# A change to a kernel

A Trainium2 kernel in raw Bass. Each change is traced through the code before it is run; then its result is given, and at the end why.

## The inputs

From the reference program:

~~~python
kernel_name = 'mk_conv_preact_d2_conv_nhwc128_r4_1607e8'
~~~

The reference program's inputs, by name, type and shape:

~~~text
x: float32 [1, 96, 96, 32]
L0_conv_mask: float32 [1, 96, 96]
L0_conv_ln_gamma: float32 [32]
L0_conv_ln_beta: float32 [32]
L0_conv_w_bias: float32 [4, 32]
L0_conv_wq: float32 [4, 32, 32]
L0_conv_wk: float32 [4, 32, 32]
L0_conv_wv: float32 [4, 32, 32]
L0_conv_wg: float32 [4, 32, 32]
L0_conv_bg: float32 [4, 32]
L0_conv_wo: float32 [32, 128]
L0_conv_bo: float32 [32]
L1_conv_mask: float32 [1, 96, 96]
L1_conv_ln_in_w: float32 [32]
L1_conv_ln_in_b: float32 [32]
L1_conv_a_g_w: float32 [32, 32]
L1_conv_a_g_b: float32 [32]
L1_conv_a_p_w: float32 [32, 32]
L1_conv_a_p_b: float32 [32]
L1_conv_b_g_w: float32 [32, 32]
L1_conv_b_g_b: float32 [32]
L1_conv_b_p_w: float32 [32, 32]
L1_conv_b_p_b: float32 [32]
L1_conv_g_w: float32 [32, 32]
L1_conv_g_b: float32 [32]
L1_conv_ln_out_w: float32 [32]
L1_conv_ln_out_b: float32 [32]
L1_conv_z_w: float32 [32, 32]
L1_conv_z_b: float32 [32]
~~~

## The kernel

This version passes the check below. Parts that the changes do not touch are left out, as marked.

~~~python
from contextlib import ExitStack
import concourse.bass as bass
from concourse import mybir
N = 96
C = 32
H = 4
HD = H * C
COPIES = 4
P = 128
TOKENS = N * N
GROUP = 4
BLOCKS = N // GROUP
GN = GROUP * N
CHUNKS = 4
CB = BLOCKS // CHUNKS
BODY = 8
PAIRS = N // 2
SLOTS = 3
U_SLOTS = 3
GATES = 3
VALUES = 2
PW = (GATES + VALUES) * C
BANK = 512
QUADS = BLOCKS // 4
TRIO = 3
SETS = BLOCKS // TRIO
MASKED = 3
TRI_BANKS = C // GROUP
FIRST_STACK = 4
POOL_QUADS = 2
PIECES = ((2, 3), (4, 5), (0, 1))
EPS = 1e-5
INF = 1e9
def triangle_kernel(nc, x, mask0, gamma0, beta0, w_bias, wq, wk, wv, wg, bg, wo, bo,
# ... lines 35 to 38 left out
    ALU = mybir.AluOpType
    ACT = mybir.ActivationFunctionType
    AX = mybir.AxisListType
    ctx = ExitStack()
    with ctx:
        def sb(name, shape, dt=f32):
            return ctx.enter_context(nc.sbuf_tensor(name, shape, dt))
        def sem(name):
            return ctx.enter_context(nc.semaphore(name))
        maps = sb("maps", [N, 3, BLOCKS, GROUP, C])
        xt = maps[:, 0]
        res = sb("res", [N, BLOCKS, GROUP, C])
        work = maps[:, 1]
        square = maps[:, 2]
        gate_sb = sb("gate_sb", [N, BLOCKS, GROUP, C])
        x_stack = sb("x_stack", [P, GROUP, BLOCKS, N], f32r)
        ident = sb("ident", [P, P])
# ... lines 56 to 70 left out
        wz_in = sb("wz_in", [C, C])
        bg_col = sb("bg_col", [HD, 1])
        bg_half = sb("bg_half", [HD, 1])
        bo_row = sb("bo_row", [N, C])
        norm_in = sb("norm_in", [6, C])
        norm_wide = sb("norm_wide", [6, C, GROUP])
        gb = sb("gb", [P, 6])
# ... lines 78 to 92 left out
        wo_t = sb("wo_t", [HD, C])
# ... lines 94 to 98 left out
        stat = sb("stat", [P, QUADS + 6])
# ... lines 100 to 112 left out
        o_sb = sb("o_sb", [HD, 2, GROUP, N])
        w_wide2 = g_sb.rearrange("p s f n -> p (s f n)")[0:C, 0:C * GROUP].rearrange("p (c f) -> p c f", f=GROUP)
        SHARED = max(3 * BLOCKS * N, 2 * C * N + BLOCKS * N)
        shared = sb("shared", [P, SHARED])
        x_t = shared[:, 0:BLOCKS * N].rearrange("p (b j) -> p b j", j=N)
        raw_t = x_t
        centered_t = shared[:, BLOCKS * N:2 * BLOCKS * N].rearrange("p (b j) -> p b j", j=N)
        squares_t = shared[:, 2 * BLOCKS * N:3 * BLOCKS * N].rearrange("p (b j) -> p b j", j=N)
        x_parts = shared[:, BLOCKS * N:3 * BLOCKS * N].rearrange("p (t b j) -> p t b j", t=2, j=N)
# ... lines 122 to 124 left out
        def by_blocks(v):
            return v.rearrange("j b f c -> j (b f c)").rearrange("j (b c f) -> j b c f", c=C, f=GROUP)
        def by_layer(v, layer):
            return v.rearrange("j b f c -> j b c f") if layer else by_blocks(v)
# ... lines 129 to 156 left out
        psum = ctx.enter_context(nc.psum_tensor("psum", [P, 8 * BANK], f32))
        banks = [psum[:, n * BANK:(n + 1) * BANK] for n in range(8)]
        bank_ug = banks[0]
        bank_o = banks[1]
# ... lines 161 to 164 left out
        x_loaded = [sem(f"x_loaded{f}") for f in range(GROUP)]
        mask_loaded = sem("mask_loaded")
        weights_loaded = sem("weights_loaded")
# ... lines 168 to 181 left out
        rows_split = sem("rows_split")
        mask_split = sem("mask_split")
        mask_spread = sem("mask_spread")
        biased = sem("biased")
        stacks_made = sem("stacks_made")
        raw_transposed = sem("raw_transposed")
        raw_copied = sem("raw_copied")
        chan_total = sem("chan_total")
        chan_mm = sem("chan_mm")
        mean_ready = sem("mean_ready")
        chan_centered = sem("chan_centered")
# ... lines 193 to 244 left out
        y_added = sem("y_added")
# ... lines 246 to 255 left out
        stored = sem("stored")
        def row(v):
            return v.rearrange("(o c) -> o c", o=1)
        def need(eng, s, value):
            if value > 0:
                eng.wait_ge(s, value)
        tri_weights = [a_g_w, b_g_w, g_w, a_p_w]
        tri_biases = [a_g_b, b_g_b, g_b, a_p_b, b_p_b, z_b]
        norm_rows = [gamma0, beta0, ln_in_w, ln_in_b, ln_out_w, ln_out_b]
        T_BEHIND, PV_BEHIND = 2, 3
        U_EARLY = 3
        U_BEFORE = 5
        O_AFTER, Y_AFTER = 4, 6
        STEPS = 2 * (BLOCKS - 1) + Y_AFTER + 1
        def live(k):
            return 0 <= k < PAIRS
        def uses(g):
            return g // 2 + 1
        BIAS_AFTER = 3
        RAW_EARLY = 4
        def raw_bank(q, layer):
            return (q + 4 * layer) % 8
        Z_AFTER = 5
        W_ALL = 3 * HD + H + 6 + C
        CONSTS = 4
        STAGED = 5
        ZEROED = 3
        WEIGHT_DMAS = 16 * (8 + len(norm_rows))
        WEIGHT2_DMAS = 16 * (3 + len(tri_weights) + len(tri_biases))
        def projection_bank(n, f):
            return banks[GROUP * (n % 2) + f]
        def projections(n, at):
            first = GROUP * (n % 2)
            outs = psum[0:N, first * BANK:(first + GROUP) * BANK].rearrange("p (f x) -> p f x", f=GROUP)[:, :, 0:TRIO * PW]
            return outs.rearrange("p f (b c) -> p f b c", b=TRIO)[:, :, :, at]
        def trio(n):
            return slice(TRIO * n, TRIO * n + TRIO)
        def z_bank(q):
            return banks[4 + q] if q < 4 else banks[q - 2]
        def store(eng, f, quads):
            at = slice(4 * quads[0], 4 * quads[-1] + 4)
            eng.dma_start(out[0, f * BLOCKS:(f + 1) * BLOCKS][at].rearrange("b j c -> j b c"),
                          square[:, at, f, :]).then_inc(stored, 16)
        inverse = tok[:, 3].rearrange("j b f -> j (b f)").rearrange("j (f b) -> j b f", f=GROUP)
        def scale_gates(eng, q):
            at = slice(4 * q, 4 * q + 4)
            return eng.tensor_tensor(gate_sb[:, at], gate_sb[:, at], inverse[:, at].unsqueeze(3).to_broadcast([N, 4, GROUP, C]),
                                     ALU.mult)
        def add_residual(eng, q):
            at = slice(4 * q, 4 * q + 4)
            return eng.tensor_tensor(square[:, at], square[:, at], res[:, at], ALU.add)
# ... lines 307 to 321 left out
            def stack(at, blocks, done):
                for k in range(COPIES):
                    sp.dma_start(x_stack[k:P:COPIES, :, at:at + blocks, :].bitcast(f32).rearrange("c f b j -> c f (b j)"),
                                 x_parts[:, k % 2, at:at + blocks, :].rearrange("p b j -> p (b j)")).then_inc(done, 16)
# ... lines 326 to 332 left out
            def stage(g):
                p = g % 2
                sp.dma_start(bias_lo[N:N + 2, p].bitcast(f32),
                             mask_flat[:, g:g + 1, :].to_broadcast([2 * GROUP, H, N])).then_inc(staged[p], 16)
                for t, split_done in enumerate((u_hi, u_lo)):
                    sp.wait_ge(split_done, g + 1)
                    for k in (2 * t, 2 * t + 1):
                        sp.dma_start(
                            u_st[k:P:COPIES, p].bitcast(f32).rearrange("c h f k -> c h (f k)"),
                            u_split[:, g % U_SLOTS, t].bitcast(f32)).then_inc(staged[p], 16)
# ... lines 343 to 365 left out
        def _(pool):
# ... lines 367 to 370 left out
            pool.wait_ge(mask_loaded, 16)
            pool.tensor_scalar(mask_v[:, :], mask_in[:, :], -1.0, INF, ALU.add, ALU.mult).then_inc(mask_split, 1)
            pool.wait_ge(mask_split, 1)
            pool.tensor_copy(mask_parts[:, 0].bitcast(f32r), mask_v[:, :]).then_inc(mask_split, 1)
# ... lines 375 to 380 left out
            for n, at in enumerate(zeros):
                pool.memset(at, 0.0).then_inc(zeroed, 1)
                pool.wait_ge(zeroed, n + 1)
            pool.wait_ge(weights_loaded, WEIGHT_DMAS)
            for to, w in ((wk_wide, wk_in.rearrange("d h c -> d (h c)")), (wv_wide, wv_in[:, :]), (wg_wide, wg_in[:, :])):
                rows, columns = w.shape
                pool.tensor_copy(to.rearrange("p (c k) -> p c k", k=COPIES),
                                 w.unsqueeze(2).to_broadcast([rows, columns, COPIES])).then_inc(copied_fourfold, 1)
            for f in range(GROUP):
                pool.wait_ge(x_loaded[f], 16)
            for n in range(CHUNKS):
                rows = slice(n * CB, (n + 1) * CB)
                pool.tensor_tensor(res[:, rows], xt[:, rows], bo_row[:, None, None, :].to_broadcast([N, CB, GROUP, C]),
                                   ALU.add).then_inc(biased, 1)
            def step_pool(k):
                if live(k - 1):
                    at = probs[:, (k - 1) % SLOTS]
                    rows = slice(2 * (k - 1) % BODY, 2 * (k - 1) % BODY + 2)
                    pool.wait_ge(rden_ready, k)
                    pool.tensor_tensor(at, at, rden[:, rows, :].unsqueeze(3).to_broadcast([N, 2, H, N]),
                                       ALU.mult).then_inc(probs_ready, 1)
                g = (k + U_BEFORE) // 2
                if k % 2 and U_EARLY <= g < BLOCKS:
                    pool.wait_ge(u_copied, g - U_EARLY + 1)
                    pool.wait_ge(staged[(g - U_SLOTS) % 2], 16 * STAGED * uses(g - U_SLOTS))
                    pool.tensor_copy(u_split[:, g % U_SLOTS, 0], u_full[:, :]).then_inc(u_hi, 1)
                    pool.wait_ge(u_hi, g + 1)
                    pool.tensor_tensor(u_split[:, g % U_SLOTS, 1], u_full[:, :], u_split[:, g % U_SLOTS, 0].bitcast(f32),
                                       ALU.subtract).then_inc(u_lo, 1)
# ... lines 410 to 420 left out
            def add_squares():
                for n in range(1, TRI_BANKS - 1):
                    pool.wait_ge(tri_squared, n + 1)
                    need(pool, squares_added, n - 1)
                    pool.tensor_tensor(square_parts, squares[:, 0] if n == 1 else square_parts, squares[:, n],
                                       ALU.add).then_inc(squares_added, 1)
            def finish_quads():
                pool.wait_ge(root_inverted, 1)
                for q in range(POOL_QUADS + 1, QUADS):
                    scale_gates(pool, q).then_inc(gates_scaled, 1)
                for q in range(POOL_QUADS):
                    pool.wait_ge(scaled_more, q + 1)
                    add_residual(pool, q).then_inc(out_more, 1)
# ... lines 434 to 436 left out
        def _(act):
            act.dma_start(mask_in[:, :], mask0[0]).then_inc(mask_loaded, 16)
            act.dma_start(wq_in[:, :, :], wq.rearrange("h d c -> d h c")).then_inc(weights_loaded, 16)
            act.dma_start(wk_in[:, :, :], wk.rearrange("h d c -> d h c")).then_inc(weights_loaded, 16)
            act.dma_start(wv_in[:, :], wv.rearrange("h d c -> (h d) c")).then_inc(weights_loaded, 16)
            act.dma_start(wg_in[:, :], wg.rearrange("h d c -> (h d) c")).then_inc(weights_loaded, 16)
            act.dma_start(wb_in[:, :], w_bias).then_inc(weights_loaded, 16)
            act.dma_start(wo_in[:, :], wo).then_inc(weights_loaded, 16)
            act.dma_start(bg_col[:, :], bg.rearrange("h (d o) -> (h d) o", o=1)).then_inc(weights_loaded, 16)
            act.dma_start(bo_row[:, :], row(bo).to_broadcast([N, C])).then_inc(weights_loaded, 16)
            def raw_copy(q, layer):
                act.wait_ge(raw_transposed, QUADS * layer + q + 1)
                act.activation(raw_t[:, 4 * q:4 * q + 4].rearrange("p b j -> p (b j)"),
                               banks[raw_bank(q, layer)][:, 0:GN], ACT.Copy,
                               accum_out=stat[:, q:q + 1]).then_inc(raw_copied, 1)
            def load_table(n, function):
                act.activation(table[:, n:n + 1], ident[0:1, 0:1], function)
            def norm_front(layer):
                for q in range(layer and RAW_EARLY, QUADS):
                    raw_copy(q, layer)
                if not layer:
                    first_weights()
                act.wait_ge(mean_ready, layer + 1)
                act.activation(squares_t, raw_t, ACT.Square, bias=stat[:, QUADS + 1:QUADS + 2],
                               accum_out=stat[:, QUADS + 2:QUADS + 3]).then_inc(chan_squared, 1)
                if not layer:
                    first_copies()
                act.wait_ge(var_ready, 2 * layer + 1)
                act.activation(stat[:, QUADS + 4:QUADS + 5], stat[:, QUADS + 3:QUADS + 4],
                               ACT.Sqrt).then_inc(root_ready, 1)
                for q in range(QUADS):
                    act.wait_ge(d_done, QUADS * layer + q + 1)
                    act.activation(work[:, 4 * q:4 * q + 4].rearrange("j b f c -> j (b f c)"),
                                   banks[q][0:N, :], ACT.Square).then_inc(d_squared, 1)
                    if not layer and q < GROUP:
                        second_diagonals(q)
                if layer:
                    act.wait_ge(z_prep_mm, 1)
                    act.activation(z_centered, bank_w[:, 0:HD], ACT.Copy)
                    act.activation(z_const, bank_w[0:N, HD:2 * HD], ACT.Copy).then_inc(z_prep_copied, 1)
                act.wait_ge(var_ready, 2 * layer + 2)
                act.activation(tok[:, 2], tok[:, 1], ACT.Sqrt).then_inc(root_ready, 1)
            def first_weights():
                act.wait_ge(weights_loaded, WEIGHT_DMAS)
                act.activation(wq_in[:, :, :], wq_in[:, :, :], ACT.Copy, scale=float(C) ** -0.5).then_inc(wq_scaled, 1)
                act.activation(w_wide[0:H], wb_in[:, :].unsqueeze(2).to_broadcast([H, C, GROUP]), ACT.Copy)
                act.activation(norm_wide[:, :, :], norm_in[:, :].unsqueeze(2).to_broadcast([6, C, GROUP]),
                               ACT.Copy).then_inc(widened, 1)
            def first_copies():
                act.wait_ge(prep_mm, 1)
                act.activation(w_all[:, :], bank_w[:, 0:W_ALL], ACT.Copy).then_inc(prep_copied, 1)
                act.wait_ge(weights2_loaded, WEIGHT2_DMAS)
                act.activation(w_wide2, wz_in[:, :].unsqueeze(2).to_broadcast([C, C, GROUP]),
                               ACT.Copy).then_inc(widened, 1)
            def second_diagonals(f):
                of = members[:, f:f + 1]
                act.wait_ge(prep2_mm, 1)
                act.activation(tri_z[:, f, :], bank_w[:, 0:C], ACT.Copy, scale=of)
                if f == GROUP - 1:
                    act.activation(mask1_t[:, :], bank_w[0:N, C:C + N], ACT.Copy).then_inc(prep2_copied, 1)
# ... lines 497 to 509 left out
            for b in range(QUADS + BIAS_AFTER):
# ... lines 511 to 514 left out
                if b >= BIAS_AFTER:
                    q = b - BIAS_AFTER
                    act.wait_ge(bias_mm, q + 1)
                    act.activation(bias_t[:, 4 * q:4 * q + 4, :].rearrange("p b j -> p (b j)"),
                                   banks[q][0:GROUP * H, 0:GN], ACT.Copy).then_inc(bias_copied, 1)
            def high_part(g):
                act.wait_ge(u_done, g + 1)
                act.activation(u_split[:, g, 0], bank_ug[:, 0:GN], ACT.Copy).then_inc(u_hi, 1)
            def step_act(k):
                if live(k):
# ... lines 525 to 532 left out
                if k % 2 == 0 and 0 <= k // 2 - 1 < BLOCKS:
                    gate_of(k // 2 - 1, (k // 2 - 1) % 2)
                for q in (2 * (k - PAIRS), 2 * (k - PAIRS) + 1):
                    if 0 <= q < RAW_EARLY:
                        raw_copy(q, 1)
            def gate_of(g, p):
                act.wait_ge(g_done, g + 1)
                act.activation(g_sb[:, p].rearrange("p i q -> p (i q)"), bank_ug[:, 0:GN], ACT.Tanh,
                               scale=0.5, bias=bg_half[:, 0:1]).then_inc(g_ready, 1)
            high_part(0)
            act.activation(bg_half[:, :], bg_col[:, :], ACT.Copy, scale=0.5)
# ... lines 544 to 546 left out
            act.activation(bias_lo[0:N, 1], bias_lo[0:N, 0, 0:1].bitcast(f32).to_broadcast([N, GROUP, H, N]),
                           ACT.Copy).then_inc(bias_copy, 1)
            high_part(2)
            for k in range(STEPS):
# ... lines 551 to 554 left out
            def zn_copy(q):
                act.wait_ge(transposed, QUADS + q + 1)
                act.activation(zn_t[:, 4 * q:4 * q + 4, :].rearrange("p b j -> p (b j)"), banks[6 + q % 2][:, 0:GN],
                               ACT.Identity, scale=w_all[:, PW:PW + 1], bias=w_all[:, PW + 1:PW + 2]).then_inc(zn_ready, 1)
# ... lines 559 to 594 left out
        def _(dve):
            chain = [0]
            def link(ins):
                chain[0] += 1
                ins.then_inc(dve_chain, 1)
                dve.wait_ge(dve_chain, chain[0])
            def split(dst, hi, src, lows):
                return dve.scalar_tensor_tensor(dst, hi.bitcast(f32), lows, src, ALU.mult, ALU.add)
# ... lines 603 to 607 left out
            dve.tensor_reduce(members[:, :], ident[:, :].rearrange("p (c f) -> p f c", f=GROUP), AX.X,
                              ALU.add).then_inc(consts_made, 1)
            dve.wait_ge(consts_made, 1)
            link(dve.tensor_scalar(lo_w[:, :], members[:, 2:3], members[:, 3:4], -1.0, ALU.add, ALU.mult))
# ... lines 612 to 614 left out
            dve.tensor_scalar(averaging[:, :, :], per_channel[:, None, :].to_broadcast([P, GROUP, C]), 1.0 / TOKENS,
                              None, ALU.mult).then_inc(consts_made, 1)
            dve.tensor_tensor(centering[:, :, :], ident[:, :].rearrange("p (f c) -> p c f", f=GROUP),
                              per_member[:, None, :].to_broadcast([P, C, GROUP]), ALU.subtract).then_inc(consts_made, 1)
            dve.tensor_scalar(lo_row[:, :], ident[0:2, 1:2], -1.0, None, ALU.mult)
            link(dve.memset(ident_r[N:P, :].bitcast(f32), 0.0))
            dve.memset(ident_r[N:N + 2, :].bitcast(f32), 1.0).then_inc(consts_made, 1)
            def norm_front(src, layer):
                def by_channel(n):
                    return stat[:, QUADS + n:QUADS + n + 1]
                dve.wait_ge(raw_copied, QUADS * (layer + 1))
                dve.tensor_reduce(by_channel(0), stat[:, 0:QUADS], AX.X, ALU.add).then_inc(chan_total, 1)
                dve.wait_ge(chan_mm, 2 * layer + 1)
                dve.tensor_scalar(by_channel(1), bank_stat[:, 0:1], -1.0, None, ALU.mult).then_inc(mean_ready, 1)
                dve.wait_ge(mean_ready, layer + 1)
                dve.tensor_scalar(centered_t, raw_t, by_channel(1), None, ALU.add).then_inc(chan_centered, 1)
                dve.wait_ge(chan_mm, 2 * layer + 2)
                dve.tensor_scalar(by_channel(3), bank_stat[:, 1:2], EPS, None, ALU.add).then_inc(var_ready, 1)
                dve.wait_ge(root_ready, 2 * layer + 1)
                link(dve.reciprocal(by_channel(5), by_channel(4)))
                scaled, unscaled = centering_r[:, :], centering[:, :, :]
                if layer:
                    scaled = scaled.rearrange("p (f c) -> p f c", f=GROUP)
                    unscaled = unscaled.rearrange("p c f -> p f c")
                else:
                    scaled = scaled.rearrange("p (c f) -> p c f", f=GROUP)
                dve.tensor_scalar(scaled, unscaled, by_channel(5), None, ALU.mult).then_inc(centering_ready, 1)
                if not layer:
                    weight_stacks()
                else:
                    z_preparation()
                for q in range(QUADS):
                    at = slice(4 * q, 4 * q + 4)
                    dve.wait_ge(d_squared, QUADS * layer + q + 1)
                    ins = dve.tensor_reduce(tok[:, 0, at], by_layer(work, layer)[:, at].rearrange("j b c f -> j b f c"),
                                            AX.X, ALU.add)
                link(ins)
                inverse_root(2 * layer + 1)
                for q in range(QUADS):
                    at = slice(4 * q, 4 * q + 4)
                    if layer:
                        dve.tensor_tensor(square[:, at],
                                          banks[q][0:N, :].rearrange("j (b f c) -> j b f c", c=C, f=GROUP),
                                          tok[:, 3, at].unsqueeze(3).to_broadcast([N, 4, GROUP, C]),
                                          ALU.mult).then_inc(normed, 1)
                    else:
                        dve.tensor_tensor(by_blocks(square)[:, at],
                                          banks[q][0:N, :].rearrange("j (b c f) -> j b c f", c=C, f=GROUP),
                                          tok[:, 3, at].unsqueeze(2).to_broadcast([N, 4, C, GROUP]),
                                          ALU.mult).then_inc(normed, 1)
            def inverse_root(before):
                dve.tensor_scalar(tok[:, 1], tok[:, 0], 1.0 / C, EPS, ALU.mult, ALU.add).then_inc(var_ready, 1)
                dve.wait_ge(root_ready, before + 1)
                link(dve.reciprocal(tok[:, 3], tok[:, 2]))
            def z_preparation():
                dve.scalar_tensor_tensor(z_centering.rearrange("p (c f) -> p c f", f=GROUP),
                                         members[:, None, :].to_broadcast([P, C, GROUP]), -1.0 / C,
                                         ident[:, :].rearrange("p (c f) -> p c f", f=GROUP), ALU.mult, ALU.add)
                dve.tensor_scalar(z_scaled, tri_z[:, :, :].rearrange("p f c -> p (f c)"), gb[:, 4:5], None, ALU.mult)
                dve.tensor_copy(beta_wide, gb[:, 5:6].to_broadcast([P, N])).then_inc(z_prepared, 1)
            def weight_stacks():
                dve.wait_ge(prep_copied, 1)
                link(dve.tensor_copy(w_hi[:, :], w_all[:, 0:3 * HD]))
                for n, dst in enumerate((wa_st, wv_st, wg_st)):
                    to = dst[:, :] if n else dst[:, :].rearrange("p (c h) -> p h c", h=H)
                    hi, w = (t[:, n * HD:(n + 1) * HD] for t in (w_hi, w_all))
                    if not n:
                        hi, w = (v.rearrange("p (h c) -> p h c", h=H) for v in (hi, w))
                    split(to, hi, w, lo_w[:, 0:1]).then_inc(stacks_made, 1)
            def chunk(n):
                return slice(n * CB, (n + 1) * CB)
            def gate_z(q):
                at = slice(4 * q, 4 * q + 4)
                dve.wait_ge(z_done, q + 1)
                return dve.tensor_tensor(square[:, at], z_bank(q)[0:N, :].rearrange("p (b f c) -> p b f c", f=GROUP, c=C),
                                         gate_sb[:, at], ALU.mult)
            def add_deviations(n):
                dve.wait_ge(deviated, n + 1)
                link(dve.tensor_tensor(sum_parts, deviations[:, 0] if n == 1 else sum_parts, deviations[:, n], ALU.add))
            def tri_statistics():
# ... lines 695 to 712 left out
                dve.tensor_scalar(tok[:, 1].rearrange("j b f -> j (b f)"), square_total, 1.0 / C, EPS,
                                  ALU.mult, ALU.add).then_inc(var_ready, 1)
                gate_z(0).then_inc(z_gated, 1)
                dve.wait_ge(root_ready, 5)
                dve.reciprocal(tok[:, 3], tok[:, 2]).then_inc(root_inverted, 1)
                dve.wait_ge(root_inverted, 1)
            norm_front(xt, 0)
            for b in range(QUADS):
                at = slice(4 * b, 4 * b + 4)
                dve.wait_ge(x_t_ready, b + 1)
# ... lines 723 to 728 left out
            def low_part(g):
                dve.wait_ge(u_hi, g + 1)
                dve.tensor_tensor(u_split[:, g, 1], bank_ug[:, 0:GN], u_split[:, g, 0].bitcast(f32),
                                  ALU.subtract).then_inc(u_lo, 1)
# ... lines 733 to 742 left out
            def rows_of(k):
                return slice(2 * k % BODY, 2 * k % BODY + 2)
            def minus_max(k):
                first = 4 + 2 * k % 4
                scores = psum[0:N, first * BANK:(first + 2) * BANK].rearrange("p (r x) -> p r x", r=2)[:, :, 0:H * N]
                dve.wait_ge(scores_done, 2 * k + 2)
                dve.tensor_reduce(neg_max[:, rows_of(k), :], scores.rearrange("p r (h k) -> p r h k", h=H),
                                  AX.X, ALU.max, negate=True).then_inc(max_ready, 1)
            def step_dve(k):
                if live(k + 1):
                    minus_max(k + 1)
                if live(k - 1):
                    dve.wait_ge(exp_done, 2 * k)
                    dve.reciprocal(rden[:, rows_of(k - 1), :], den[:, rows_of(k - 1), :]).then_inc(rden_ready, 1)
                j = k - T_BEHIND
                if live(j):
                    dve.wait_ge(t_done, j + 1)
                    need(dve, pv_done, j - 1)
                    dve.tensor_copy(turned[0:N, j % 2].rearrange("p r x -> p (r x)"),
                                    psum[0:N, 2 * BANK:4 * BANK]).then_inc(t_ready, 1)
                g = (k + U_BEFORE) // 2
                if k % 2 and U_EARLY <= g < BLOCKS:
                    dve.wait_ge(u_done, g + 1)
                    dve.wait_ge(u_lo, g)
                    dve.tensor_copy(u_full[:, :], bank_ug[:, 0:GN]).then_inc(u_copied, 1)
                y, g = (k - Y_AFTER) // 2, (k - O_AFTER) // 2
                if k % 2 == 0 and 0 <= y < BLOCKS:
                    dve.wait_ge(y_done, y + 1)
                if k % 2 == 0 and 0 <= g < BLOCKS:
                    dve.wait_ge(pv_done, 2 * g + 2)
                    dve.wait_ge(g_ready, g + 1)
                    dve.scalar_tensor_tensor(o_sb[:, g % 2].rearrange("p i q -> p (i q)"),
                                             g_sb[:, g % 2].rearrange("p i q -> p (i q)"), 1.0, bank_o[:, 0:GN],
                                             ALU.add, ALU.mult).then_inc(o_ready, 1)
                if k % 2 == 0 and 0 <= y < BLOCKS:
                    dve.wait_ge(biased, CHUNKS)
                    rows = res[:, y:y + 1].rearrange("p b f c -> p (b f c)")
                    dve.tensor_tensor(rows, bank_o[0:N, GN:BANK], rows, ALU.add).then_inc(y_added, 1)
            low_part(2)
            minus_max(0)
            for k in range(STEPS):
                step_dve(k)
            dve.wait_ge(y_added, BLOCKS)
            norm_front(res, 1)
            dve.wait_ge(prep2_copied, 1)
            mask_rows = mask1_t[:, :].rearrange("p (f b) -> p f b", f=GROUP)
            def mask_values(n):
                dve.wait_ge(proj_done, n + 1)
                need(dve, ab_ready, n + 1 - MASKED)
                dve.tensor_tensor(masked[n % MASKED], projections(n, slice(GATES * C, PW)),
                                  mask_rows[:, :, trio(n)].unsqueeze(3).to_broadcast([N, GROUP, TRIO, VALUES * C]),
                                  ALU.mult).then_inc(values_masked, 1)
# ... lines 795 to 812 left out
        def _(pe):
            pe.wait_ge(ident_made, 1)
            def fourfold(bank, at, w, moving):
                return pe.matmul(bank[:, at], w, moving, start=True, stop=True)
            def to_groups(at, w, moving):
                for f in range(GROUP):
                    mm = pe.matmul(bank_w[f * C:(f + 1) * C, at], w, moving, start=True, stop=True)
                return mm
            def wide(w):
                return w.rearrange("p c f -> p (c f)")
            def raw_transposes(src, q, layer):
                for n in range(4):
                    mm = pe.transpose(banks[raw_bank(q, layer)][:, n * N:(n + 1) * N],
                                      src[:, 4 * q + n].rearrange("j f c -> j (f c)"), ident[0:N, 0:N])
                mm.then_inc(raw_transposed, 1)
            def norm_front(src, layer):
                for q in range(layer and RAW_EARLY, QUADS):
                    raw_transposes(src, q, layer)
                mean = averaging[:, :, :].rearrange("p f c -> p (f c)")
                pe.wait_ge(chan_total, layer + 1)
                pe.matmul(bank_stat[:, 0:1], mean, stat[:, QUADS:QUADS + 1], start=True, stop=True).then_inc(chan_mm, 1)
                if not layer:
                    first_weights()
                pe.wait_ge(chan_squared, layer + 1)
                pe.matmul(bank_stat[:, 1:2], mean, stat[:, QUADS + 2:QUADS + 3],
                          start=True, stop=True).then_inc(chan_mm, 1)
                if not layer:
                    second_weights()
                pe.wait_ge(centering_ready, layer + 1)
                for q in range(QUADS):
                    for n in range(4):
                        mm = pe.matmul(banks[q][0:N, n * HD:(n + 1) * HD], centered_t[:, 4 * q + n, :],
                                       centering_r[:, :], start=True, stop=True)
                    mm.then_inc(d_done, 1)
                if layer:
                    pe.wait_ge(z_prepared, 1)
                    z_weights = tri_z[:, :, :].rearrange("p f c -> p (f c)")
                    pe.matmul(bank_w[:, 0:HD], z_centering, z_scaled, start=True, stop=True)
                    pe.matmul(bank_w[0:N, HD:2 * HD], ones_r[:, :],
                              tri_b[:, None, PW:PW + C].to_broadcast([P, GROUP, C]), start=True, stop=False)
                    pe.matmul(bank_w[0:N, HD:2 * HD], beta_wide, z_weights, start=False, stop=True).then_inc(z_prep_mm, 1)
            def block_transposes(q, layer, read):
                pe.wait_ge(normed, QUADS * layer + q + 1)
                need(pe, read, q - 1)
                if layer and q == 1:
                    pe.wait_ge(z_prep_copied, 1)
                for n in range(4):
                    src = (square[:, 4 * q + n].rearrange("p f c -> p (f c)") if layer else
                           by_blocks(square)[:, 4 * q + n].rearrange("p c f -> p (c f)"))
                    mm = pe.transpose(banks[6 + q % 2][:, n * N:(n + 1) * N], src, ident[0:N, 0:N])
                mm.then_inc(transposed, 1)
            def first_weights():
                pe.wait_ge(weights_loaded, WEIGHT_DMAS)
                pe.wait_ge(wq_scaled, 1)
                pe.wait_ge(copied_fourfold, 3)
                for h in range(H):
                    fourfold(bank_w, slice(h * C, (h + 1) * C), wk_wide[:, h * HD:(h + 1) * HD], wq_in[:, h, :])
                fourfold(bank_w, slice(HD, 2 * HD), wv_wide, ident[:, :])
                fourfold(bank_w, slice(2 * HD, 3 * HD), wg_wide, ident[:, :])
                pe.wait_ge(widened, 1)
                pe.transpose(bank_w[:, 3 * HD:3 * HD + H], wide(w_wide[0:H]), ident[0:H, 0:H])
                pe.transpose(bank_w[:, 3 * HD + H:3 * HD + H + 6], wide(norm_wide[:, :, :]), ident[0:6, 0:6])
                pe.transpose(bank_w[:, 3 * HD + H + 6:W_ALL], wo_in[:, :], ident[0:C, 0:C]).then_inc(prep_mm, 1)
            def second_weights():
                pe.wait_ge(prep_copied, 1)
                pe.wait_ge(widened, 2)
                pe.transpose(bank_w[:, 0:C], wide(w_wide2), ident[0:C, 0:C])
                pe.transpose(bank_w[0:N, C:C + N], mask1_in[:, :], ident[0:N, 0:N]).then_inc(prep2_mm, 1)
            pe.wait_ge(consts_made, CONSTS)
            for f in range(GROUP):
                pe.wait_ge(x_loaded[f], 16)
            norm_front(xt, 0)
            pe.wait_ge(prep2_copied, 1)
            to_groups(slice(0, HD), tri_in[:, :], ident[:, :])
            to_groups(slice(HD, PW), tri_in2[:, :], ident[0:C, 0:C])
            to_groups(slice(PW, PW + 2), norm_in[:, :], ident[0:6, 2:4]).then_inc(tri_stack_mm, 1)
            pe.wait_ge(tri_stack_copied, 1)
            for b in range(QUADS + BIAS_AFTER - 1):
# ... lines 891 to 900 left out
            def x_block(g):
                return x_stack[:, :, g:g + 1, :].rearrange("p f b j -> p f (b j)")
            def u_projection(g):
                need(pe, u_lo, min(g, U_EARLY))
                need(pe, u_copied, g - U_EARLY)
                need(pe, g_ready, g - U_EARLY)
                pe.matmul(bank_ug[:, 0:GN], wa_st[:, :], x_block(g), start=True, stop=True).then_inc(u_done, 1)
            def scores_of(r):
                g, i = r // GROUP, r % GROUP
                p = g % 2
                if i == 0:
                    pe.wait_ge(staged[p], 16 * STAGED * uses(g))
                need(pe, exp_done, r - 3)
                scores = bank_s[r % 4][0:N, 0:H * N]
                pe.matmul(scores, x_stack[:, i, g, :], u_st[:, p, :, i, :], start=True, stop=False)
                pe.matmul(scores, ident_r[:, :], bias_hi[:, :, :].rearrange("p h k -> p (h k)"),
                          start=False, stop=False)
                pe.matmul(scores, ident_r[:, :], bias_lo[:, p, i].rearrange("p h k -> p (h k)"),
                          start=False, stop=True).then_inc(scores_done, 1)
            def step_pe(k):
                for r in (2 * k + 2, 2 * k + 3):
                    if r < N:
                        scores_of(r)
                    elif r < N + RAW_EARLY:
                        pe.wait_ge(exp_done, r - 3)
                        pe.wait_ge(y_added, 4 * (r - N) + 4)
                        raw_transposes(res, r - N, 1)
                g = (k + U_BEFORE) // 2
                if k % 2 and U_EARLY <= g < BLOCKS:
                    if g >= FIRST_STACK:
                        pe.wait_ge(stacked_more, 16 * COPIES * ((g - FIRST_STACK) // 2 + 1))
                    u_projection(g)
                g = k // 2 - 1
                if k % 2 == 0 and 0 <= g < BLOCKS:
                    need(pe, u_copied, min(g + 1, BLOCKS - U_EARLY))
                    need(pe, g_ready, g)
                    pe.matmul(bank_ug[:, 0:GN], wg_st[:, :], x_block(g), start=True, stop=True).then_inc(g_done, 1)
                j = k - T_BEHIND
                if live(j):
                    need(pe, t_ready, j)
                    for n in range(2):
                        g, i = (2 * j + n) // GROUP, (2 * j + n) % GROUP
                        pe.matmul(bank_t[n][0:N, GN:BANK], x_stack[:, i, g, :], wv_st[:, :], start=True, stop=True)
                    pe.wait_ge(probs_ready, j + 1)
                    for n in range(2):
                        for h in range(H):
                            mm = pe.transpose(bank_t[n][0:N, h * N:(h + 1) * N], probs[:, j % SLOTS, n, h, :], ident[0:N, 0:N])
                    mm.then_inc(t_done, 1)
                j = k - PV_BEHIND
                if live(j):
                    pe.wait_ge(t_ready, j + 1)
                    if j % 2 == 0:
                        need(pe, o_ready, j // 2)
                        need(pe, y_added, j // 2 - 1)
                    for n in range(2):
                        i = (2 * j + n) % GROUP
                        for h in range(H):
                            mm = pe.matmul(bank_o[h * C:(h + 1) * C, i * N:(i + 1) * N],
                                           turned[:, j % 2, n, GN + h * C:GN + (h + 1) * C],
                                           turned[:, j % 2, n, h * N:(h + 1) * N], start=True, stop=True)
                    mm.then_inc(pv_done, 1)
                y = (k - Y_AFTER) // 2
                if k % 2 == 0 and 0 <= y < BLOCKS:
                    pe.wait_ge(o_ready, y + 1)
                    need(pe, y_added, y)
                    for i in range(GROUP):
                        mm = pe.matmul(bank_o[0:N, GN + i * C:GN + (i + 1) * C], o_sb[:, y % 2, i, :], wo_t[:, :],
                                       start=True, stop=True)
                    mm.then_inc(y_done, 1)
            pe.wait_ge(stacked, 16 * COPIES)
            pe.wait_ge(stacks_made, 3)
# ... lines 972 to 980 left out
            pe.wait_ge(bias_copy, 1)
            for k in range(STEPS):
                step_pe(k)
            pe.wait_ge(y_added, BLOCKS)
            norm_front(res, 1)
            def project(n):
                need(pe, gates_ready, 2 * (n - 1))
                for f in range(GROUP):
                    pe.matmul(projection_bank(n, f)[0:N, 0:TRIO * PW], ones_r[:, :],
                              tri_b[:, None, 0:PW].to_broadcast([P, TRIO, PW]), start=True, stop=False)
                for b in range(TRIO):
                    for f in range(GROUP):
                        at = slice(f * C, (f + 1) * C)
                        mm = pe.matmul(projection_bank(n, f)[0:N, b * PW:(b + 1) * PW], zn_t[at, TRIO * n + b, :],
                                       w_all[at, 0:PW], start=False, stop=b == TRIO - 1)
                mm.then_inc(proj_done, 1)
            for q in range(QUADS):
                block_transposes(q, 1, zn_ready)
            for n in range(SETS):
                if n < 2:
                    pe.wait_ge(normed, 2 * QUADS)
                    pe.wait_ge(zn_ready, QUADS if n else 1)
                project(n)
            pe.wait_ge(gates_ready, 2 * SETS)
# ... lines 1005 to 1027 left out
_INS = ["x", "L0_conv_mask", "L0_conv_ln_gamma", "L0_conv_ln_beta", "L0_conv_w_bias", "L0_conv_wq",
# ... lines 1029 to 1032 left out
def kernel(**inputs):
# ... lines 1034 to 1039 left out
    for name in _INS:
        a = _np.ascontiguousarray(inputs[name])
        arrays[f"in_{name}"] = a
        args.append(nc.dram_tensor(f"in_{name}", a.shape, _mybir.dt.from_np(a.dtype), kind="ExternalInput").ap())
    args.append(nc.dram_tensor("out_y", inputs["x"].shape, _mybir.dt.float32, kind="ExternalOutput").ap())
# ... lines 1045 to 1048 left out
~~~

## The check

Each version is built for the chip and then run in the instruction-level simulator with its race detector on. The run must end, and the outputs must be finite and agree with the reference within bounds. A version can fail by a data race, a semaphore race, a deadlock, NaN or inf, wrong values, a read of memory that it has not written, or a refusal by the build. The simulator fills memory that was never written with NaN and refuses most reads of bytes that still belong to an earlier tile. The race detector takes semaphore waits and drains, with what follows from them, as order. Queue order serves between TensorE's matmuls and transposes, except in the row-tile case below; on another engine it does not order a compute instruction's write after an earlier compute instruction's read, whatever the distance. It also counts as data races, when nothing orders them, two engines on one PSUM bank and 32-partition quadrant, reads included; two matmuls from different row tiles of one tiling mode into one bank and quadrant; and two Pool instructions in which different Q7 cores both read or both write the same 16 partitions, the cores being counted from each operand's start partition. A wait on an engine's compute instruction covers its earlier compute instructions. Most reads of SBUF or PSUM bytes last written under another tensor's name are refused, padding included.

## Change 1, to the kernel above

~~~diff
--- before.py
+++ after.py
@@ -11,8 +11,6 @@
 GROUP = 4
 BLOCKS = N // GROUP
 GN = GROUP * N
-CHUNKS = 4
-CB = BLOCKS // CHUNKS
 BODY = 8
 PAIRS = N // 2
 SLOTS = 3
@@ -47,7 +45,9 @@
             return ctx.enter_context(nc.semaphore(name))
         maps = sb("maps", [N, 3, BLOCKS, GROUP, C])
         xt = maps[:, 0]
-        res = sb("res", [N, BLOCKS, GROUP, C])
+        res_memory = sb("res_memory", [P, BLOCKS * HD])
+        res = res_memory[0:N].rearrange("j (b f c) -> j b f c", f=GROUP, c=C)
+        input_t = res_memory[:, BLOCKS * (HD - N):].rearrange("p (b j) -> p b j", j=N)
         work = maps[:, 1]
         square = maps[:, 2]
         gate_sb = sb("gate_sb", [N, BLOCKS, GROUP, C])
@@ -71,7 +71,8 @@
         wz_in = sb("wz_in", [C, C])
         bg_col = sb("bg_col", [HD, 1])
         bg_half = sb("bg_half", [HD, 1])
-        bo_row = sb("bo_row", [N, C])
+        bo_col = sb("bo_col", [HD, 1])
+        token_sums = sb("token_sums", [HD, BLOCKS])
         norm_in = sb("norm_in", [6, C])
         norm_wide = sb("norm_wide", [6, C, GROUP])
         gb = sb("gb", [P, 6])
@@ -115,7 +116,7 @@
         SHARED = max(3 * BLOCKS * N, 2 * C * N + BLOCKS * N)
         shared = sb("shared", [P, SHARED])
         x_t = shared[:, 0:BLOCKS * N].rearrange("p (b j) -> p b j", j=N)
-        raw_t = x_t
+        raw_t = (input_t, x_t)
         centered_t = shared[:, BLOCKS * N:2 * BLOCKS * N].rearrange("p (b j) -> p b j", j=N)
         squares_t = shared[:, 2 * BLOCKS * N:3 * BLOCKS * N].rearrange("p (b j) -> p b j", j=N)
         x_parts = shared[:, BLOCKS * N:3 * BLOCKS * N].rearrange("p (t b j) -> p t b j", t=2, j=N)
@@ -182,7 +183,7 @@
         rows_split = sem("rows_split")
         mask_split = sem("mask_split")
         mask_spread = sem("mask_spread")
-        biased = sem("biased")
+        res_copied = sem("res_copied")
         stacks_made = sem("stacks_made")
         raw_transposed = sem("raw_transposed")
         raw_copied = sem("raw_copied")
@@ -272,15 +273,16 @@
         def uses(g):
             return g // 2 + 1
         BIAS_AFTER = 3
-        RAW_EARLY = 4
-        def raw_bank(q, layer):
-            return (q + 4 * layer) % 8
+        RES_EARLY = 4
+        RES_BANKS = 4
+        def res_bank(q):
+            return 4 + q % RES_BANKS
         Z_AFTER = 5
         W_ALL = 3 * HD + H + 6 + C
         CONSTS = 4
         STAGED = 5
         ZEROED = 3
-        WEIGHT_DMAS = 16 * (8 + len(norm_rows))
+        WEIGHT_DMAS = 16 * (7 + GROUP + len(norm_rows))
         WEIGHT2_DMAS = 16 * (3 + len(tri_weights) + len(tri_biases))
         def projection_bank(n, f):
             return banks[GROUP * (n % 2) + f]
@@ -386,12 +388,6 @@
                 rows, columns = w.shape
                 pool.tensor_copy(to.rearrange("p (c k) -> p c k", k=COPIES),
                                  w.unsqueeze(2).to_broadcast([rows, columns, COPIES])).then_inc(copied_fourfold, 1)
-            for f in range(GROUP):
-                pool.wait_ge(x_loaded[f], 16)
-            for n in range(CHUNKS):
-                rows = slice(n * CB, (n + 1) * CB)
-                pool.tensor_tensor(res[:, rows], xt[:, rows], bo_row[:, None, None, :].to_broadcast([N, CB, GROUP, C]),
-                                   ALU.add).then_inc(biased, 1)
             def step_pool(k):
                 if live(k - 1):
                     at = probs[:, (k - 1) % SLOTS]
@@ -443,27 +439,35 @@
             act.dma_start(wb_in[:, :], w_bias).then_inc(weights_loaded, 16)
             act.dma_start(wo_in[:, :], wo).then_inc(weights_loaded, 16)
             act.dma_start(bg_col[:, :], bg.rearrange("h (d o) -> (h d) o", o=1)).then_inc(weights_loaded, 16)
-            act.dma_start(bo_row[:, :], row(bo).to_broadcast([N, C])).then_inc(weights_loaded, 16)
-            def raw_copy(q, layer):
-                act.wait_ge(raw_transposed, QUADS * layer + q + 1)
-                act.activation(raw_t[:, 4 * q:4 * q + 4].rearrange("p b j -> p (b j)"),
-                               banks[raw_bank(q, layer)][:, 0:GN], ACT.Copy,
+            for f in range(GROUP):
+                act.dma_start(bo_col[f * C:(f + 1) * C, :], bo.rearrange("(c o) -> c o", o=1)).then_inc(weights_loaded, 16)
+            def raw_copy(q):
+                act.wait_ge(raw_transposed, q + 1)
+                act.activation(input_t[:, 4 * q:4 * q + 4].rearrange("p b j -> p (b j)"),
+                               banks[q][:, 0:GN], ACT.Copy,
                                accum_out=stat[:, q:q + 1]).then_inc(raw_copied, 1)
+            def res_copy(q):
+                act.wait_ge(raw_transposed, QUADS + q + 1)
+                act.activation(res[:, 4 * q:4 * q + 4].rearrange("j b f c -> j (b f c)"), banks[res_bank(q)][0:N, :],
+                               ACT.Copy).then_inc(res_copied, 1)
             def load_table(n, function):
                 act.activation(table[:, n:n + 1], ident[0:1, 0:1], function)
             def norm_front(layer):
-                for q in range(layer and RAW_EARLY, QUADS):
-                    raw_copy(q, layer)
                 if not layer:
+                    for q in range(QUADS):
+                        raw_copy(q)
                     first_weights()
                 act.wait_ge(mean_ready, layer + 1)
-                act.activation(squares_t, raw_t, ACT.Square, bias=stat[:, QUADS + 1:QUADS + 2],
+                act.activation(squares_t, raw_t[layer], ACT.Square, bias=stat[:, QUADS + 1:QUADS + 2],
                                accum_out=stat[:, QUADS + 2:QUADS + 3]).then_inc(chan_squared, 1)
                 if not layer:
                     first_copies()
                 act.wait_ge(var_ready, 2 * layer + 1)
                 act.activation(stat[:, QUADS + 4:QUADS + 5], stat[:, QUADS + 3:QUADS + 4],
                                ACT.Sqrt).then_inc(root_ready, 1)
+                if layer:
+                    for q in range(RES_EARLY, QUADS):
+                        res_copy(q)
                 for q in range(QUADS):
                     act.wait_ge(d_done, QUADS * layer + q + 1)
                     act.activation(work[:, 4 * q:4 * q + 4].rearrange("j b f c -> j (b f c)"),
@@ -533,8 +537,8 @@
                 if k % 2 == 0 and 0 <= k // 2 - 1 < BLOCKS:
                     gate_of(k // 2 - 1, (k // 2 - 1) % 2)
                 for q in (2 * (k - PAIRS), 2 * (k - PAIRS) + 1):
-                    if 0 <= q < RAW_EARLY:
-                        raw_copy(q, 1)
+                    if 0 <= q < RES_EARLY:
+                        res_copy(q)
             def gate_of(g, p):
                 act.wait_ge(g_done, g + 1)
                 act.activation(g_sb[:, p].rearrange("p i q -> p (i q)"), bank_ug[:, 0:GN], ACT.Tanh,
@@ -619,15 +623,19 @@
             dve.tensor_scalar(lo_row[:, :], ident[0:2, 1:2], -1.0, None, ALU.mult)
             link(dve.memset(ident_r[N:P, :].bitcast(f32), 0.0))
             dve.memset(ident_r[N:N + 2, :].bitcast(f32), 1.0).then_inc(consts_made, 1)
-            def norm_front(src, layer):
+            def norm_front(layer):
                 def by_channel(n):
                     return stat[:, QUADS + n:QUADS + n + 1]
-                dve.wait_ge(raw_copied, QUADS * (layer + 1))
-                dve.tensor_reduce(by_channel(0), stat[:, 0:QUADS], AX.X, ALU.add).then_inc(chan_total, 1)
+                if layer:
+                    dve.wait_ge(y_added, BLOCKS)
+                else:
+                    dve.wait_ge(raw_copied, QUADS)
+                sums = token_sums[:, :] if layer else stat[:, 0:QUADS]
+                dve.tensor_reduce(by_channel(0), sums, AX.X, ALU.add).then_inc(chan_total, 1)
                 dve.wait_ge(chan_mm, 2 * layer + 1)
                 dve.tensor_scalar(by_channel(1), bank_stat[:, 0:1], -1.0, None, ALU.mult).then_inc(mean_ready, 1)
                 dve.wait_ge(mean_ready, layer + 1)
-                dve.tensor_scalar(centered_t, raw_t, by_channel(1), None, ALU.add).then_inc(chan_centered, 1)
+                dve.tensor_scalar(centered_t, raw_t[layer], by_channel(1), None, ALU.add).then_inc(chan_centered, 1)
                 dve.wait_ge(chan_mm, 2 * layer + 2)
                 dve.tensor_scalar(by_channel(3), bank_stat[:, 1:2], EPS, None, ALU.add).then_inc(var_ready, 1)
                 dve.wait_ge(root_ready, 2 * layer + 1)
@@ -681,8 +689,6 @@
                     if not n:
                         hi, w = (v.rearrange("p (h c) -> p h c", h=H) for v in (hi, w))
                     split(to, hi, w, lo_w[:, 0:1]).then_inc(stacks_made, 1)
-            def chunk(n):
-                return slice(n * CB, (n + 1) * CB)
             def gate_z(q):
                 at = slice(4 * q, 4 * q + 4)
                 dve.wait_ge(z_done, q + 1)
@@ -716,7 +722,7 @@
                 dve.wait_ge(root_ready, 5)
                 dve.reciprocal(tok[:, 3], tok[:, 2]).then_inc(root_inverted, 1)
                 dve.wait_ge(root_inverted, 1)
-            norm_front(xt, 0)
+            norm_front(0)
             for b in range(QUADS):
                 at = slice(4 * b, 4 * b + 4)
                 dve.wait_ge(x_t_ready, b + 1)
@@ -775,15 +781,13 @@
                                              g_sb[:, g % 2].rearrange("p i q -> p (i q)"), 1.0, bank_o[:, 0:GN],
                                              ALU.add, ALU.mult).then_inc(o_ready, 1)
                 if k % 2 == 0 and 0 <= y < BLOCKS:
-                    dve.wait_ge(biased, CHUNKS)
-                    rows = res[:, y:y + 1].rearrange("p b f c -> p (b f c)")
-                    dve.tensor_tensor(rows, bank_o[0:N, GN:BANK], rows, ALU.add).then_inc(y_added, 1)
+                    dve.scalar_tensor_tensor(x_t[:, y, :], bank_o[:, GN:GN + N], bo_col[:, 0:1], input_t[:, y, :],
+                                             ALU.add, ALU.add, accum_out=token_sums[:, y:y + 1]).then_inc(y_added, 1)
             low_part(2)
             minus_max(0)
             for k in range(STEPS):
                 step_dve(k)
-            dve.wait_ge(y_added, BLOCKS)
-            norm_front(res, 1)
+            norm_front(1)
             dve.wait_ge(prep2_copied, 1)
             mask_rows = mask1_t[:, :].rearrange("p (f b) -> p f b", f=GROUP)
             def mask_values(n):
@@ -820,19 +824,30 @@
                 return mm
             def wide(w):
                 return w.rearrange("p c f -> p (c f)")
-            def raw_transposes(src, q, layer):
+            def raw_transposes(q):
                 for n in range(4):
-                    mm = pe.transpose(banks[raw_bank(q, layer)][:, n * N:(n + 1) * N],
-                                      src[:, 4 * q + n].rearrange("j f c -> j (f c)"), ident[0:N, 0:N])
+                    mm = pe.transpose(banks[q][:, n * N:(n + 1) * N],
+                                      xt[:, 4 * q + n].rearrange("j f c -> j (f c)"), ident[0:N, 0:N])
                 mm.then_inc(raw_transposed, 1)
-            def norm_front(src, layer):
-                for q in range(layer and RAW_EARLY, QUADS):
-                    raw_transposes(src, q, layer)
+            def res_transposes(q):
+                need(pe, res_copied, q + 1 - RES_BANKS)
+                for n in range(4):
+                    mm = pe.transpose(banks[res_bank(q)][0:N, n * HD:(n + 1) * HD], x_t[:, 4 * q + n, :], ident[:, :])
+                mm.then_inc(raw_transposed, 1)
+            def norm_front(layer):
+                if not layer:
+                    for q in range(QUADS):
+                        raw_transposes(q)
                 mean = averaging[:, :, :].rearrange("p f c -> p (f c)")
+                if layer:
+                    pe.wait_ge(res_copied, RES_EARLY)
                 pe.wait_ge(chan_total, layer + 1)
                 pe.matmul(bank_stat[:, 0:1], mean, stat[:, QUADS:QUADS + 1], start=True, stop=True).then_inc(chan_mm, 1)
                 if not layer:
                     first_weights()
+                else:
+                    for q in range(RES_EARLY, QUADS):
+                        res_transposes(q)
                 pe.wait_ge(chan_squared, layer + 1)
                 pe.matmul(bank_stat[:, 1:2], mean, stat[:, QUADS + 2:QUADS + 3],
                           start=True, stop=True).then_inc(chan_mm, 1)
@@ -840,6 +855,8 @@
                     second_weights()
                 pe.wait_ge(centering_ready, layer + 1)
                 for q in range(QUADS):
+                    if layer and q in (res_bank(n) for n in range(RES_EARLY, QUADS)):
+                        pe.wait_ge(res_copied, QUADS)
                     for n in range(4):
                         mm = pe.matmul(banks[q][0:N, n * HD:(n + 1) * HD], centered_t[:, 4 * q + n, :],
                                        centering_r[:, :], start=True, stop=True)
@@ -881,7 +898,7 @@
             pe.wait_ge(consts_made, CONSTS)
             for f in range(GROUP):
                 pe.wait_ge(x_loaded[f], 16)
-            norm_front(xt, 0)
+            norm_front(0)
             pe.wait_ge(prep2_copied, 1)
             to_groups(slice(0, HD), tri_in[:, :], ident[:, :])
             to_groups(slice(HD, PW), tri_in2[:, :], ident[0:C, 0:C])
@@ -921,10 +938,10 @@
                 for r in (2 * k + 2, 2 * k + 3):
                     if r < N:
                         scores_of(r)
-                    elif r < N + RAW_EARLY:
+                    elif r < N + RES_EARLY:
                         pe.wait_ge(exp_done, r - 3)
                         pe.wait_ge(y_added, 4 * (r - N) + 4)
-                        raw_transposes(res, r - N, 1)
+                        res_transposes(r - N)
                 g = (k + U_BEFORE) // 2
                 if k % 2 and U_EARLY <= g < BLOCKS:
                     if g >= FIRST_STACK:
@@ -964,7 +981,7 @@
                     pe.wait_ge(o_ready, y + 1)
                     need(pe, y_added, y)
                     for i in range(GROUP):
-                        mm = pe.matmul(bank_o[0:N, GN + i * C:GN + (i + 1) * C], o_sb[:, y % 2, i, :], wo_t[:, :],
+                        mm = pe.matmul(bank_o[i * C:(i + 1) * C, GN:GN + N], wo_t[:, :], o_sb[:, y % 2, i, :],
                                        start=True, stop=True)
                     mm.then_inc(y_done, 1)
             pe.wait_ge(stacked, 16 * COPIES)
@@ -981,8 +998,7 @@
             pe.wait_ge(bias_copy, 1)
             for k in range(STEPS):
                 step_pe(k)
-            pe.wait_ge(y_added, BLOCKS)
-            norm_front(res, 1)
+            norm_front(1)
             def project(n):
                 need(pe, gates_ready, 2 * (n - 1))
                 for f in range(GROUP):
~~~

### Trace

1. The diff, hunk by hunk.
- `CHUNKS`, `CB` and `chunk` go.
- `res_memory` [128, 3072] holds `res` (partitions 0-95, all columns) and `input_t` (columns 768-3071).
- `bo_row` becomes `bo_col` [128,1]; `token_sums` [128,24] is new.
- `raw_t` becomes `(input_t, x_t)`.
- Semaphore `biased` becomes `res_copied`.
- `raw_bank` becomes `res_bank(q) = 4 + q % 4`.
- `WEIGHT_DMAS` becomes 16*(7+4+6).
- Pool loses its residual preparation and its `x_loaded` waits.
- ACT: four `bo_col` DMAs; `raw_copy` only for layer 0; `res_copy` from banks 4-7 into `res`.
- DVE: layer-1 sums come from `token_sums`; the y step becomes a `scalar_tensor_tensor` into `x_t`.
- PE: `res_transposes` from `x_t`, new `res_copied` waits, and the y matmul with its operands exchanged.

2. Space. `res_memory` has the 12288 bytes per partition that `res` had. `bo_row` gave up 128 bytes; `bo_col` and `token_sums` take 4 + 96. No growth worth a sum.

3. DMA count. ACT issues wq, wk, wv, wg, wb, wo, bg = 7, then 4 for `bo_col`, and six norm rows come besides: 17*16 = 272, equal to `WEIGHT_DMAS`. Does DVE see `bo_col` landed? DVE waits `prep_copied`; ACT waited `prep_mm`; PE waited `weights_loaded` at the full 272. The Trainium skill's DMA page says only the full count means landed. Four slices of 32 partitions cover all 128. Closed.

4. y layout. `x_stack[:, i, g, :]` makes i the group member f. The new `pe.matmul(bank_o[i * C:(i + 1) * C, GN:GN + N], wo_t[:, :], o_sb[:, y % 2, i, :])` has lhsT [128,32] and rhs [128,96], so the output is [32 c, 96 j] at partitions 32i: (f c) on partitions, j free. `input_t[:, y, :]` comes from the transpose of `xt[:, 4q+n]` as (f c) by j. They match. Columns 384-479 fit in bank 1, and i = 0..3 write all 128 partitions that DVE reads. Output partitions 0/32/64/96 are the column tiles, with one row start, 0. No open accumulation is lost to `start=True`: PV matmuls are single start/stop ones on other columns.

5. Is bank 1 touched by two engines at once, now that the y write reaches the fourth quadrant? Trip k=10: PE runs PV j=7, then Y y=2, which waits `o_ready` 3 and `y_added` 2. DVE waits `y_done` 3, then `pv_done` 8 (g=3), reads `bank_o[:, 0:GN]`, then reads columns 384-479 and raises `y_added` to 3. PE at k=11 has PV j=8 waiting `o_ready` 4 and `y_added` 3, so it starts after both reads. First trip k=6: Y y=0 waits `o_ready` 1; DVE waits `y_done` 1 before reading g=1. Last, k=52: y=23, and no PV follows. The waits cover whole-bank exclusion, fourth quadrant included.

6. Operands of the new DVE instruction: one PSUM input, one SBUF input and an SBUF scalar; output and accumulator are in SBUF, all fp32, starting at partition 0. Only one tensor is in PSUM, as the Trainium skill's PSUM page requires. (y + bo) + x is the old sum. `accum_out` takes the sum over j into column y; `tensor_reduce` over 24 columns gives the per-partition total that `averaging` expects. How the builder handles `accum_out` here is not visible.

7. `x_t` is now written from k=6 instead of after the loop. Who still reads it? The stack DMAs read `x_parts`, columns 2304-6911, not `x_t` (0-2303). The layer-0 readers come before attention: PE reads are covered by `y_done`, and ACT writes by the `x_t_ready` wait. DVE's own earlier reads need more than queue order; PE's stack waits, followed by `u_done` and later PE waits in DVE, put a path after them. Lines 122-124 and 723-728 are left out, so another alias of these columns cannot be examined. What is printed shows no conflict.

8. Does `res_copy` destroy `input_t` blocks not yet read? Block y sits at columns 768+96y. `res_copy(q)` writes 512q to 512q+511. q=0: no overlap. q=1: up to column 1023, y=0..2. q=2: up to 1535, y=0..7. q=3: up to 2047, y=8..13. PE waits `y_added` 4, 8, 12, 16 before these transposes, and ACT waits `raw_transposed` 7..10. The tightest, q=3, needs 14 blocks and has 16. q=4,5 overlap y=13..23; PE issues them only after `chan_total` 2, which DVE raises after `y_added` 24. Closed, also for ACT's own layer-0 read by `Square`: `chan_squared`, PE and `var_ready` bring it back to ACT.

9. Banks of the early transposes. r=96..99 go to banks 4..7 after `exp_done` 93..96, so rows 92..95 are consumed. Output is [96,128] four times, 512 columns exactly, and `x_t` blocks 4q..4q+3 are covered by the same `y_added` wait. ACT does q=0,1 at k=48 and q=2,3 at k=49.
For q=4,5 `need(pe, res_copied, q + 1 - RES_BANKS)` gives 1 and 2, already met by the wait for 4.

10. Layer-1 cycle question: PE waits `res_copied` 4 (ACT's loop supplies it, with no dependence on the statistics), then `chan_total` 2, the mean matmul, transposes 4 and 5, then `chan_squared` 2. ACT: `mean_ready` 2, `Square`, `var_ready` 3, root, then copies 4 and 5. PE's second statistics matmul needs only `Square`, so `var_ready` 3 arrives. PE's d matmuls run 0-3, then wait `res_copied` 6, which ACT reaches before its first `d_done` wait. No cycle.

11. Bank overlap in that stretch. Copies 4,5 read banks 4,5 while d goes to 0-3; banks 0-3 are free through `o_ready`, `y_added` and `t_ready`. `bank_stat` is defined in left-out lines. The wait for four copies frees 6 and 7, while banks 4 and 5 would be unsafe beside copies 4,5. `block_transposes` guards `z_prep_copied` at bank 7, pointing to `bank_w` = 7. The index of `bank_stat` stays unseen.

12. Consumers of `res`. Pool's `add_residual` waits `root_inverted`; DVE by then has waited `d_squared` 12, and ACT raises that after `res_copy(5)`. The data is the x_t transpose: j on partitions, (f c) free in block order, the old layout. `raw_copied` now ends at 6, and DVE asks 6. The removed Pool waits protected only Pool's `xt` reads, which are gone.

13. Weighing. No printed line gives a fault. The riskiest new access is `res_copy(3)` over `input_t`, closed by `pe.wait_ge(y_added, 4 * (r - N) + 4)`, 16 against 14 needed. Residual doubts are the unseen `bank_stat`, aliases of `shared`, and any unseen use of a removed name. The forecast is a pass.

Verdict before the run: it passes the check (chance of passing: 86 in 100).

### Result

The version passed the check. It also gave the right result on a Trainium2 chip.

## Why change 1 passed

A near version failed with a data race:

~~~text
PsumBankConflict: PSUM bank conflict (core 0): PE WRITE(psum) and the earlier Activation READ(psum) both use PSUM bank 6, partitions 0-31, and nothing orders them: the earlier instruction is Activation instruction #474 and engine PE is only synchronized with Activation instructions through #471.
Prior Instruction I-1275 : ACT Activation wait:S[raw_transposed]>=9 out=[dt.float32@res_memory_set+1024:[[3072, 96], [1, 512]]] in=[dt.float32@psum_set+3072:[[4096, 96], [1, 512]], 0, 1, 0] func=ActivationFunctionType.Copy  update:S[res_copied]++1
[cut]
~~~

From that version to this one:

~~~diff
--- before.py
+++ after.py
@@ -840,4 +840,6 @@
                         raw_transposes(q)
                 mean = averaging[:, :, :].rearrange("p f c -> p (f c)")
+                if layer:
+                    pe.wait_ge(res_copied, RES_EARLY)
                 pe.wait_ge(chan_total, layer + 1)
                 pe.matmul(bank_stat[:, 0:1], mean, stat[:, QUADS:QUADS + 1], start=True, stop=True).then_inc(chan_mm, 1)
~~~

The weakest place is the first layer-1 statistics matmul. `chan_total` now comes from `token_sums` after `dve.wait_ge(y_added, BLOCKS)`, so it says nothing about ACT's copies out of banks 4-7. In the kernel before, DVE waited `raw_copied` at 12 first, so PE's `chan_total` wait covered those bank reads.

`pe.wait_ge(res_copied, RES_EARLY)` restores the order. ACT raises the count once per copy, so 4 covers `res_copy(0)` to `res_copy(3)`, banks 4 to 7.

The near version lacks only these two lines. Its message names the ACT read with `raw_transposed` >= 9, which is 6+2+1, hence `res_copy(2)`; PSUM offset 3072 is bank 6, and output offset 1024 is 2*512. PE was synchronized with Activation only through #471, the read is #474. The message does not name the PE instruction; it is likely the matmul into `bank_stat[:, 0:1]`, whose bank definition is left out, because transposes 4 and 5 write banks 4 and 5, and the `d` matmuls write 0 to 5.

The deciding rule, stated by the check and the PSUM page of the Trainium skill, is that two engines on one bank and quadrant need an order, even at different columns.

The trace in hindsight. Step 11 came nearest: "The wait for four copies frees 6 and 7". It left `bank_stat` unseen and did not say that `chan_total` no longer carries the copies. Step 13 ranked `res_copy(3)` over `input_t` highest; its 16 against 14 recounts correctly, but the near version broke elsewhere.

Step 7 is false in "instead of after the loop". `raw_copy(q, 1)` for q=0..3 already wrote `x_t` at k=48 and 49, and `STEPS` is 53.

Two smaller slips changed nothing. In step 8, `res_copy(2)` writes columns 1024 to 1535, which overlap blocks y=2..7, not y=0..7; the highest block, which decides the wait, is right. In step 6, the old order was y + (x + bo), so (y + bo) + x is the same sum only up to rounding.

Steps 6, 7 and 11 rested partly on unseen matters: `accum_out`, aliases of `shared`, and `bank_stat`. The pass settles them for the check, and the chip's result was right.

To carry over. When a semaphore's producer is moved to a new data source, list what the old wait also ordered, such as another engine's PSUM bank reads, and find the wait that now covers each one.
